# A change to a kernel

A Trainium2 kernel in raw Bass. Each change is traced through the code before it is run; then its result is given, and at the end why.

## The inputs

From the reference program:

~~~python
kernel_name = 'mk_sandwich_d2_jaxref_r8_8b0e7a'
~~~

The reference program's inputs, by name, type and shape:

~~~text
L0_attn_hidden_states: float32 [8, 256, 128]
L0_attn_Wq: float32 [128, 128]
L0_attn_bq: float32 [128]
L0_attn_Wqa: float32 [128, 16]
L0_attn_bqa: float32 [16]
L0_attn_Wk: float32 [128, 128]
L0_attn_bk: float32 [128]
L0_attn_Wka: float32 [128, 16]
L0_attn_bka: float32 [16]
L0_attn_Wt: float32 [128, 128]
L0_attn_bt: float32 [128]
L0_ffn_Wqkv: float32 [6, 128, 3072]
L0_ffn_q_scale: float32 [6, 64]
L0_ffn_k_scale: float32 [6, 64]
L0_ffn_Wo: float32 [6, 1024, 128]
L0_ffn_ln_g: float32 [6, 128]
L0_ffn_ln_b: float32 [6, 128]
L0_ffn_W1: float32 [6, 128, 682]
L0_ffn_b1: float32 [6, 682]
L0_ffn_W2: float32 [6, 341, 128]
L0_ffn_b2: float32 [6, 128]
L1_attn_W_left: float32 [256, 128]
L1_attn_conv_w: float32 [256, 1, 4]
L1_attn_conv_b: float32 [256]
L1_attn_W_delta: float32 [256, 256]
L1_attn_b_delta: float32 [256]
L1_attn_W_B: float32 [16, 256]
L1_attn_W_C: float32 [16, 256]
L1_attn_A_log: float32 [16]
L1_attn_W_right: float32 [256, 128]
L1_attn_ln_g: float32 [256]
L1_attn_ln_b: float32 [256]
L1_attn_W_out: float32 [128, 256]
L1_ffn_gate_w: float32 [128, 8]
L1_ffn_w1: float32 [8, 128, 512]
L1_ffn_w2: float32 [8, 512, 128]
~~~

## The kernel

This version passes the check below. Parts that the changes do not touch are left out, as marked.

~~~python
from contextlib import ExitStack
import numpy as np
import concourse.bass as bass
from concourse import mybir
F32 = mybir.dt.float32
ALU = mybir.AluOpType
ACT = mybir.ActivationFunctionType
AX = mybir.AxisListType
B, S, C = 8, 256, 128
T = B * S
CH = 512
NCH = T // CH
H0, DH0 = 16, 8
DEPTH, HEADS, DH, WIN = 6, 16, 64, 32
INNER = HEADS * DH
NP = HEADS // 2
UNIT = 512
NU = T // UNIT
DI = 341
FB = [(0, 128), (128, 128), (256, DI - 256)]
# ... lines 21 to 23 left out
DN, DS = 256, 16
E8, CAP, HID = 8, 64, 512
ACT_SET = "natural_log_exp_and_others"
def view(buf, col, *pattern, p0=0, rows=128):
    a = buf[p0:p0 + rows, 0:1]
    return bass.AP(a.tensor, a.offset + col, [[a.ap[0][0], rows]] + [list(x) for x in pattern])
class Pool:
# ... lines 31 to 42 left out
    def sb(self, name, cols, rows=128):
        return self.mem.enter_context(self.nc.sbuf_tensor(name, [rows, cols], F32))
    def banks(self, name):
        return [self.mem.enter_context(self.nc.psum_tensor(f"{name}{i}", [128, CH], F32)) for i in range(8)]
# ... lines 47 to 51 left out
        self.eng, self.sem, self.n = eng, sem, 0
# ... lines 53 to 57 left out
    def __init__(self, m, con, tag, scratch=None):
        self.mean, self.cen, self.sq, self.var, self.rs0, self.rs, self.out = con.norm_sems
# ... lines 60 to 97 left out
def additive_attention(nc, io, x, con):
    scale = 1.0 / float(np.sqrt(DH0))
    with Pool(nc) as m:
        wq, wk, wt = m.sb("a_wq", C), m.sb("a_wk", C), m.sb("a_wt", C)
        wqa, wka = m.sb("a_wqa", H0), m.sb("a_wka", H0)
        bias = m.sb("a_bias", 3)
# ... lines 104 to 109 left out
        bank = m.banks("a_bank")
# ... lines 111 to 125 left out
        def _(pe):
# ... lines 127 to 132 left out
            for turn, (src, wgt, done) in enumerate(((q, wqa, s_q), (k, wka, s_mqk))):
                for c in range(NCH):
                    pe.wait_ge(done, c + 1 if turn == 0 else B)
                    pe.matmul(bank[c][0:H0, :], wgt[:, :], src[:, c * CH:(c + 1) * CH],
                              start=True, stop=True).then_inc(s_score, 1)
                for c in range(NCH):
                    pe.wait_ge(s_soft, turn + 1)
# ... lines 140 to 149 left out
        def _(act):
# ... lines 151 to 153 left out
            for c in range(NCH):
                act.wait_ge(s_qmm, c + 1)
                act.activation(q[:, c * CH:(c + 1) * CH], bank[c][:, :], ACT.Identity, bias=bias[:, 0:1]).then_inc(s_q, 1)
            for c in range(NCH):
                act.wait_ge(s_kmm, c + 1)
                act.activation(k[:, c * CH:(c + 1) * CH], bank[4 + c][:, :], ACT.Identity, bias=bias[:, 1:2]).then_inc(s_k, 1)
            for turn in range(2):
                act.wait_ge(s_soft0, turn + 1)
                act.activation(w[:, :], w[:, :], ACT.Exp).then_inc(s_exp, 1)
            for b in range(B):
                if b == 0:
                    act.wait_ge(s_dve_pooled, 2)
                act.activation(h[:, b * S:(b + 1) * S], q[:, b * S:(b + 1) * S], ACT.Copy,
                               scale=pool_k[:, b:b + 1]).then_inc(s_wv, 1)
            n2.scalar(act, bank, con.eps)
        @block.vector
        def _(dve):
# ... lines 171 to 175 left out
            for turn, (src, pooled) in enumerate(((q, pool_q), (k, pool_k))):
                for c in range(NCH):
                    dve.wait_ge(s_score, turn * NCH + c + 1)
# ... lines 179 to 181 left out
                dve.tensor_tensor(w3, w3, view(mx, 0, [1, B], [0, S], rows=H0), ALU.subtract).then_inc(s_soft0, 1)
                dve.wait_ge(s_exp, turn + 1)
                step(dve.tensor_reduce(sm[:, :], w3, AX.X, ALU.add))
                step(dve.reciprocal(rc[:, :], sm[:, :]))
                dve.tensor_tensor(w3, w3, view(rc, 0, [1, B], [0, S], rows=H0), ALU.mult).then_inc(s_soft, 1)
                for c in range(NCH):
                    dve.wait_ge(s_wide, turn * NCH + c + 1)
# ... lines 189 to 194 left out
                dve.wait_ge(s_dve_pooled, turn + 1)
                if turn == 0:
                    dve.wait_ge(s_k, NCH)
                    for b in range(B):
                        dve.tensor_scalar(k[:, b * S:(b + 1) * S], k[:, b * S:(b + 1) * S], pool_q[:, b:b + 1],
                                          None, ALU.mult).then_inc(s_mqk, 1)
                    dve.wait_ge(s_mqk, B)
            for c in range(NCH):
                dve.wait_ge(s_tmm, c + 1)
                dve.scalar_tensor_tensor(out=prod[:, c * CH:(c + 1) * CH], in0=bank[c][:, :], scalar=bias[:, 2:3],
                                         in1=q[:, c * CH:(c + 1) * CH], op0=ALU.add, op1=ALU.add).then_inc(s_y, 1)
# ... lines 206 to 209 left out
            dve.tensor_tensor(x[:, :], x[:, :], h[:, :], ALU.add).then_inc(s_x, 1)
def need(eng, sem, value):
    if not isinstance(value, int) or value > 0:
        eng.wait_ge(sem, value)
def norm_block(nc, m, tag, con, ps, src, dst, add_to=None, scratch=None):
    n = Norm(m, con, tag, scratch)
    banks = [view(ps, k * CH, [1, CH]) for k in range(8)]
    s_add = m.sem(f"{tag}_added")
    with nc.Block() as block:
        @block.tensor
        def _(pe):
            n.tensor(pe, con.ones, banks, src, lambda c: None)
        @block.scalar
        def _(act):
            nc.scalar.preload_act_table_set(ACT_SET)
            n.scalar(act, banks, con.eps)
        @block.vector
        def _(dve):
            n.vector_centre(dve, banks, src)
            n.vector_scale(dve, dst)
            if add_to is not None:
                dve.wait_ge(n.out, n.n + NCH)
                dve.tensor_tensor(add_to[:, :], add_to[:, :], dst[:, :], ALU.add).then_inc(s_add, 1)
def local_attention(nc, io, x, con):
    NI = DEPTH * NU
    LAST = NI - 1
    with Pool(nc) as m:
        y = m.sb("y_t", T)
        ps = m.mem.enter_context(nc.psum_tensor("f_ps", [128, 8 * CH], F32))
        wq, wk, wv, wo = (m.sb(f"f_{n}", INNER) for n in ("wq", "wk", "wv", "wo"))
        w1, w2 = m.sb("f_w1", 2 * DI), m.sb("f_w2", 3 * C)
        cols = m.sb("f_cols", DEPTH * 13)
        fcol = m.sb("f_fcol", 9)
        base_c, base_s = m.sb("f_basec", 2 * S), m.sb("f_bases", 2 * S)
        tab_c, tab_s = m.sb("f_tabc", 2 * S), m.sb("f_tabs", 2 * S)
        same_head, ident = m.sb("f_same", C), m.sb("f_ident", C)
        mask, halves = m.sb("f_mask", 4 * 64), m.sb("f_halves", 2)
        xs = m.sb("f_xs", UNIT)
        v = m.sb("f_v", 8 * CH)
        raw, sq, shuf, rot, rn = (m.sb(f"f_{n}", 2 * UNIT) for n in ("raw", "sq", "shuf", "rot", "rn"))
        KOFF = UNIT + WIN
        qk = [m.sb(f"f_qk{b}", KOFF + UNIT) for b in range(2)]
        s = [m.sb(f"f_s{b}", UNIT) for b in range(2)]
        mx, sm, rc = m.sb("f_max", 8), m.sb("f_sum", 8), m.sb("f_rcp", 8)
        ptz = m.sb("f_ptz", 8 * 96)
        o = m.sb("f_o", NP * UNIT)
        norm_block(nc, m, "f_ln1", con, ps, x, y, scratch=(o, v))
# ... lines 257 to 266 stand in the diff
                  (halves[:, :], io["k_halves"])]
        n_const = 16 * len(consts)
        body = ExitStack()
        block = body.enter_context(nc.Block())
# ... lines 271 to 281 stand in the diff
                sp.dma_start(w1[:, :], io["f_w1"][r]).then_inc(sem["w1"], 16)
                need(sp, sem["w2_mm"], t)
                sp.dma_start(w2[:, :], io["f_w2"][r]).then_inc(sem["w2"], 16)
            load(sp, sem["const"], consts)
            weights(0, 0)
            with sp.Fori(1, DEPTH) as r:
                weights(r, r * NU)
# ... lines 289 to 328 stand in the diff
                        keys = (view(t, KOFF + WIN * w, [-WIN, 2], [1, WIN], p0=64 * h, rows=64) if w % 2 == 0
                                else view(t, KOFF + WIN * (w - 1), [1, 2 * WIN], p0=64 * h, rows=64))
                        mm = pe.matmul(view(ps, (4 + h) * CH + (w // 4) * 64, [1, 64], p0=WIN * (w % 4), rows=WIN),
                                       t[64 * h:64 * h + 64, WIN * w:WIN * w + WIN], keys, start=True, stop=True)
# ... lines 333 to 349 stand in the diff
                        mm = pe.matmul(view(ps, 7 * CH + 64 * p, [1, n], p0=64 * h, rows=64),
                                       v[64 * h:64 * h + 64, p * CH + 64 * j:p * CH + 64 * j + 64],
# ... lines 352 to 422 stand in the diff
                need(act, sem["straight"], i * 8 + j)
                act.activation(view(raw, 0, [UNIT, 2], [1, UNIT]), bank(0, 2), ACT.Copy).then_inc(sem["raw"], 1)
                need(act, sem["raw"], i * 8 + j + 1)
                need(act, sem["n_mm"], i * 8 + j)
                act.activation(sq[:, :], raw[:, :], ACT.Square).then_inc(sem["sq"], 1)
# ... lines 428 to 440 stand in the diff
                act.activation(view(ptz, 64, [96, 7], [1, 32]), view(ps, 6 * CH + 64, [64, 7], [1, 32]), ACT.Copy,
# ... lines 442 to 494 stand in the diff
                need(pool, sem["raw"], i * 8 + j + 1)
                need(pool, sem["tab"], i + 1)
                need(pool, sem["qk"], i * 8 + j)
                pool.tensor_tensor(view(rot, 0, [S, 4], [1, S]), view(raw, 0, [S, 4], [1, S]),
                                   view(tab_c, 0, [S, 2], [0, 2], [1, S]), ALU.mult).then_inc(sem["straight"], 1)
# ... lines 500 to 512 stand in the diff
                dve.tensor_scalar(to[0:64, :], y[0:64, bass.ds(unit * UNIT, UNIT)], 1.0, None, ALU.mult)
                for b in range(2):
                    mm = dve.tensor_scalar(to[64:128, b * S + 1:b * S + S], y[64:128, bass.ds(unit * UNIT + b * S, S - 1)],
                                           1.0, None, ALU.mult)
                mm.then_inc(done, 1)
            def tables(i):
                need(dve, sem["straight"], i * 8)
                need(dve, sem["turned"], i * 8)
                for k in range(2):
                    for tab, base, n in ((tab_c, base_c, 0), (tab_s, base_s, 1)):
                        ins = dve.tensor_scalar(tab[:, k * S:k * S + S], base[:, k * S:k * S + S],
                                                cols[:, bass.ds((i // NU) * 13 + (2 * k + n), 1)], None, ALU.mult)
                ins.then_inc(sem["tab"], 1)
            def rotate(i, j):
                need(dve, sem["raw"], i * 8 + j + 1)
                need(dve, sem["rot"], i * 8 + j)
                dve.sem_inc(sem["ahead"], 1)
                dve.stream_shuffle(shuf[:, :], raw[:, :], [(p + 16) % 32 for p in range(32)]).then_inc(sem["shuf"], 1)
                need(dve, sem["shuf"], i * 8 + j + 1)
                need(dve, sem["tab"], i + 1)
                dve.tensor_tensor(view(shuf, 0, [S, 4], [1, S]), view(shuf, 0, [S, 4], [1, S]),
                                  view(tab_s, 0, [S, 2], [0, 2], [1, S]), ALU.mult).then_inc(sem["turned"], 1)
            def normalise(i, j):
                need(dve, sem["rot"], i * 8 + j + 1)
                need(dve, sem["rn"], i * 8 + j + 1)
                dve.scalar_tensor_tensor(out=view(qk[j % 2], 0, [KOFF, 2], [1, UNIT]), in0=view(rn, 0, [UNIT, 2], [1, UNIT]),
                                         scalar=1e12, in1=view(rot, 0, [UNIT, 2], [1, UNIT]),
                                         op0=ALU.min, op1=ALU.mult).then_inc(sem["qk"], 1)
# ... lines 541 to 548 stand in the diff
                dve.tensor_reduce(mx[:, :], view(t, 0, [64, 8], [1, 64]), AX.X, ALU.max).then_inc(sem["max"], 1)
                need(dve, sem["max"], i * 8 + j + 1)
                dve.tensor_tensor(view(t, 0, [64, 8], [1, 64]), view(t, 0, [64, 8], [1, 64]), view(mx, 0, [1, 8], [0, 64]),
                                  ALU.subtract).then_inc(sem["shift"], 1)
            def soft_b(i, j):
                t = s[j % 2]
                need(dve, sem["exp"], i * 8 + j + 1)
                dve.tensor_reduce(sm[:, :], view(t, 0, [64, 8], [1, 64]), AX.X, ALU.add).then_inc(sem["sum"], 1)
                need(dve, sem["sum"], i * 8 + j + 1)
                dve.reciprocal(rc[:, :], sm[:, :]).then_inc(sem["rcp"], 1)
# ... lines 559 to 606 stand in the diff
            for t in (xs, xs2):
                dve.memset(view(t, 0, [S, 2], [1, 1], p0=64, rows=64), 0.0)
            for t in qk:
# ... lines 610 to 625 stand in the diff
    BF16 = mybir.dt.bfloat16
    K = DN // 128
    with Pool(nc) as m:
        ps = m.mem.enter_context(nc.psum_tensor("s_ps", [128, 8 * CH], F32))
        wl, wr = m.sb("s_wl", DN), m.sb("s_wr", DN)
        wd, wbc, wo = m.sb("s_wd", K * DN), m.sb("s_wbc", K * 2 * DS), m.sb("s_wo", K * C)
        cols = m.sb("s_cols", K * 8)
        alog, aneg, ae, al = (m.sb(f"s_{n}", DS) for n in ("alog", "aneg", "ae", "al"))
        ones2 = m.sb("s_ones2", C)
        z = m.sb("s_z", T)
        left, xl, gate, delta, dx = (m.sb(f"s_{n}", K * T) for n in ("left", "xl", "gate", "delta", "dx"))
        bc, res = m.sb("s_bc", T, rows=32), m.sb("s_res", T, rows=32)
        parts = m.mem.enter_context(nc.sbuf_tensor("s_parts", [96, T], BF16))
        bc_part = m.mem.enter_context(nc.sbuf_tensor("s_bcpart", [32, T], BF16))
        pick = m.mem.enter_context(nc.sbuf_tensor("s_pick", [96, 2 * DS * C], BF16))
        decay = [m.sb(f"s_decay{k}", T) for k in range(K)]
        st = [m.sb(f"s_state{k}", T) for k in range(K)]
        ysum = m.sb("s_ysum", K * T)
        bank = lambda k, n=1, rows=128: view(ps, k * CH, [1, n * CH], rows=rows)
        norm_block(nc, m, "s_ln1", con, ps, x, z, scratch=(left, xl))
        sem = {n: m.sem("s_" + n) for n in (
            "load pick left_mm left conv xl right_mm gate dpre_mm dpre dabs dexp dlog dsum bc_mm bc split a_in a0 a1 a2 zero dx "
            "b_mm c_mm decay drive scan out acc seen step prod mean cen sq var lv rstd nrm aff o_mm o").split()}
        D0 = K
        loads = [(wl[:, :], io["s_wl"]), (wr[:, :], io["s_wr"]), (wd[:, :], io["s_wd"]), (wbc[:, :], io["s_wbc"]),
                 (wo[:, :], io["s_wo"]), (cols[:, :], io["s_cols"]), (alog[:, :], io["s_alog"]),
                 (ones2[:, :], io["k_ones2"]), (dx[0:96, :], io["k_pick"])]
# ... lines 653 to 656 left out
        def _(sp):
            load(sp, sem["load"], loads)
        @block.tensor
        def _(pe):
# ... lines 661 to 671 left out
            for k in range(K):
                for c in range(NCH):
                    pe.wait_ge(sem["gate"], 4 * k + c + 1)
# ... lines 675 to 695 left out
            for c in range(NCH):
# ... lines 697 to 699 left out
                mm.then_inc(sem["mean"], 1)
            for c in range(NCH):
                pe.wait_ge(sem["sq"], K * (c + 1))
# ... lines 703 to 705 left out
                mm.then_inc(sem["var"], 1)
# ... lines 707 to 713 left out
        def _(act):
# ... lines 715 to 717 left out
            act.activation(ae[:, :], ae[:, :], ACT.Exp, scale=-1.0).then_inc(sem["a1"], 1)
            act.wait_ge(sem["a1"], 1)
            act.activation(al[:, :], ae[:, :], ACT.Ln, bias=1.0).then_inc(sem["a2"], 1)
            act.activation(pick[:, :], dx[0:96, :], ACT.Copy).then_inc(sem["pick"], 1)
            for n in range(8):
                act.wait_ge(sem["left_mm"], n + 1)
                act.activation(left[:, n * CH:n * CH + CH], bank(n), ACT.Copy).then_inc(sem["left"], 1)
            for n in range(8):
                act.wait_ge(sem["right_mm"], n + 1)
                act.activation(gate[:, n * CH:n * CH + CH], bank(n), ACT.Silu).then_inc(sem["gate"], 1)
# ... lines 728 to 730 left out
            for k in range(K):
# ... lines 732 to 734 left out
                act.activation(left[:, k * T:k * T + T], left[:, k * T:k * T + T], ACT.Exp, scale=-1.0).then_inc(sem["dexp"], 1)
                act.wait_ge(sem["dexp"], k + 1)
                act.activation(left[:, k * T:k * T + T], left[:, k * T:k * T + T], ACT.Ln, bias=1.0).then_inc(sem["dlog"], 1)
            act.wait_ge(sem["a_in"], 3)
            act.wait_ge(sem["dx"], K)
            act.wait_ge(sem["zero"], 1)
            nc.scalar.preload_act_table_set(ACT_SET)
            with act.Fori(0, DS) as n:
                for k in range(K):
                    act.wait_ge(sem["scan"], n * K + k - K + D0 + 1)
                    act.sem_inc(sem["seen"], 1)
                    act.activation(view(decay[k], 1, [S, B], [1, S - 1]), view(delta, k * T + 1, [S, B], [1, S - 1]),
                                   ACT.Exp, scale=aneg[:, bass.ds(n, 1)]).then_inc(sem["decay"], 1)
# ... lines 748 to 750 left out
                    act.wait_ge(sem["cen"], K * c + k + 1)
                    act.activation(left[:, a], ysum[:, a], ACT.Square).then_inc(sem["sq"], 1)
            for c in range(NCH):
                a = slice(c * CH, c * CH + CH)
                act.wait_ge(sem["var"], c + 1)
# ... lines 756 to 758 left out
            for c in range(NCH):
                for k in range(K):
                    a = slice(k * T + c * CH, k * T + c * CH + CH)
                    act.wait_ge(sem["nrm"], K * c + k + 1)
                    act.activation(ysum[:, a], ysum[:, a], ACT.Identity, scale=cols[:, 8 * k + 6:8 * k + 7],
                                   bias=cols[:, 8 * k + 7:8 * k + 8]).then_inc(sem["aff"], 1)
# ... lines 765 to 771 left out
            pool.memset(ysum[:, :], 0.0).then_inc(sem["zero"], 1)
            pool.wait_ge(sem["zero"], 1)
# ... lines 774 to 845 left out
                dve.wait_ge(sem["mean"], c + 1)
                for k in range(K):
                    a = slice(k * T + c * CH, k * T + c * CH + CH)
                    dve.tensor_tensor(ysum[:, a], ysum[:, a], bank(c), ALU.subtract).then_inc(sem["cen"], 1)
# ... lines 850 to 853 left out
                    dve.wait_ge(sem["sq"], K * c + k + 1)
# ... lines 855 to 857 left out
def experts(nc, io, x, con):
    BE, HB = B * E8, HID // 128
    with Pool(nc) as m:
        ps = m.mem.enter_context(nc.psum_tensor("e_ps", [128, 8 * CH], F32))
        gate, ident, iota = m.sb("e_gate", E8), m.sb("e_ident", C), m.sb("e_iota", CAP)
# ... lines 863 to 865 left out
        row, mark, slot = (m.sb(f"e_{n}", S, rows=BE) for n in ("row", "mark", "slot"))
# ... lines 867 to 871 left out
        w1, w2 = ([m.sb(f"e_{n}{b}", HID) for b in range(2)] for n in ("w1", "w2"))
        h = [m.sb(f"e_h{b}", HB * CH) for b in range(2)]
        yout = m.sb("e_y", E8 * CH)
        bank = lambda k, n=CH, col=0, rows=128: view(ps, k * CH + col, [1, n], rows=rows)
# ... lines 876 to 879 left out
        sem = {n: m.sem("e_" + n) for n in names}
# ... lines 881 to 911 left out
            pe.wait_ge(sem["slot"], 2)
# ... lines 913 to 928 left out
                    mm.then_inc(sem["gather"], 1)
# ... lines 930 to 946 left out
                                  start=True, stop=True).then_inc(sem["h_mm"], 1)
# ... lines 948 to 973 left out
                    act.wait_ge(sem["gather"], b + 1)
# ... lines 975 to 983 left out
                        act.wait_ge(sem["h_mm"], (g * 2 + b) * HB + k + 1)
# ... lines 985 to 997 left out
                    pool.wait_ge(sem["gather"], 2 * g + 2)
# ... lines 999 to 1030 left out
            dve.tensor_tensor(slot[:, :], slot[:, :], mark[:, :], ALU.mult).then_inc(sem["slot"], 1)
            dve.wait_ge(sem["slot"], 1)
            dve.tensor_scalar(slot[:, :], slot[:, :], -1.0, None, ALU.add).then_inc(sem["slot"], 1)
# ... lines 1034 to 1051 left out
class Constants:
    def __init__(self, nc, ctx, io):
# ... lines 1054 to 1056 left out
        def sb(name, cols, rows=128):
            return ctx.enter_context(nc.sbuf_tensor(name, [rows, cols], F32))
        self.ones = sb("k_ones", C)
        self.head8 = sb("k_head8", C, rows=H0)
        self.eps_t = sb("k_eps", 1)
        self.eps = self.eps_t[:, 0:1]
# ... lines 1063 to 1065 left out
def sandwich(nc, io, out, stages=4, first=1):
    with ExitStack() as sems, ExitStack() as ctx:
        x = ctx.enter_context(nc.sbuf_tensor("x_t", [128, T], F32))
        con = Constants(nc, ctx, io)
# ... lines 1070 to 1094 left out
def constants():
# ... lines 1096 to 1101 left out
    half = np.arange(0, DH, 2, dtype=f)
# ... lines 1103 to 1110 left out
    for name, t in (("k_cos", np.cos(freqs)), ("k_sin", np.sin(freqs) * sign)):
        qk = np.concatenate([(t * xscale).T[order], (t * (f(1.0) / xscale)).T[order]], 1)
# ... lines 1113 to 1116 left out
    seen = np.where(own, c % WIN <= i, c % WIN >= i)
# ... lines 1118 to 1127 left out
def arrange(i):
# ... lines 1129 to 1141 left out
    w2 = np.zeros((DEPTH, 3, 128, C), np.float32)
    b1 = np.zeros((DEPTH, 2, 3, 128), np.float32)
    b1_in = np.asarray(i["L0_ffn_b1"]).reshape(DEPTH, 2, DI)
    for f, (f0, n) in enumerate(FB):
# ... lines 1146 to 1148 left out
    cols = np.zeros((128, DEPTH, 13), np.float32)
# ... lines 1150 to 1156 left out
    def rows(w):
# ... lines 1158 to 1169 left out
def kernel(**inputs):
# ... lines 1171 to 1174 left out
    io = {n: nc.dram_tensor("in_" + n, a.shape, mybir.dt.from_np(a.dtype), kind="ExternalInput").ap() for n, a in arrays.items()}
# ... lines 1176 to 1179 left out
~~~

## The check

Each version is built for the chip and then run in the instruction-level simulator with its race detector on. The run must end, and the outputs must be finite and agree with the reference within bounds. A version can fail by a data race, a semaphore race, a deadlock, NaN or inf, wrong values, a read of memory that it has not written, or a refusal by the build. The simulator fills memory that was never written with NaN and refuses most reads of bytes that still belong to an earlier tile.

## Change 1, to the kernel above

~~~diff
--- before.py
+++ after.py
@@ -257,10 +257,23 @@
         xs2, cen, sq2, xn = (m.sb(f"f_{n}", UNIT) for n in ("xs2", "cen", "sq2", "xn"))
         gate, hid = m.sb("f_gate", 3 * UNIT), m.sb("f_hid", 3 * UNIT)
         sem = {n: m.sem("f_" + n) for n in (
-            "const wv wqk wo w1 w2 zero xs v_mm v a_mm raw sq n_mm ln rn shuf turned straight rot qk s_mm masked max "
+            "const wv0 wv1 wqk0 wqk1 wo w1 w2 zero xs v_mm v a_mm raw sq n_mm ln rn shuf turned straight rot qk s_mm masked max "
             "shift exp sum rcp p t_mm ptz pv_mm o wo_mm y1 xs2 mean cen sq2 var ln2 rs2 scaled xn g_mm gelu h_mm hid "
             "w2_mm y2 fcol tab seen ahead").split()}
         Y0, H0_, G0 = NU, 1, 1
+        GBANK = (2, 0, 1)
+        def iterations(eng, slot):
+            for j in range(5, 8):
+                slot(-1, j, False, True, False)
+            for j in range(8):
+                slot(0, j, True, True, False)
+            with eng.Fori(1, LAST) as i:
+                for j in range(8):
+                    slot(i, j, True, True, True)
+            for j in range(8):
+                slot(LAST, j, True, False, True)
+            for j in range(8):
+                slot(NI, j, False, False, True)
         bank = lambda k, n=1: view(ps, k * CH, *([[CH, n]] if n > 1 else []), [1, CH])
         consts = [(cols[:, :], io["f_cols"]), (base_c[:, :], io["k_cos"]), (base_s[:, :], io["k_sin"]),
                   (same_head[:, :], io["k_same"]), (ident[:, :], io["k_ident"]), (mask[:, :], io["k_mask"]),
@@ -271,11 +284,12 @@
         @block.sync
         def _(sp):
             def weights(r, t):
-                need(sp, sem["v_mm"], t * 8)
-                sp.dma_start(wv[:, :], io["f_wv"][r]).then_inc(sem["wv"], 16)
-                need(sp, sem["a_mm"], t * 8)
-                sp.dma_start(wq[:, :], io["f_wq"][r]).then_inc(sem["wqk"], 16)
-                sp.dma_start(wk[:, :], io["f_wk"][r]).then_inc(sem["wqk"], 16)
+                for k, half in enumerate((slice(0, CH), slice(CH, INNER))):
+                    need(sp, sem["a_mm"], t * 8 - (4 if k == 0 else 0))
+                    sp.dma_start(wq[:, half], io["f_wq"][r][:, half]).then_inc(sem[f"wqk{k}"], 16)
+                    sp.dma_start(wk[:, half], io["f_wk"][r][:, half]).then_inc(sem[f"wqk{k}"], 16)
+                    need(sp, sem["v_mm"], t * 8 - (4 if k == 0 else 0))
+                    sp.dma_start(wv[:, half], io["f_wv"][r][:, half]).then_inc(sem[f"wv{k}"], 16)
                 need(sp, sem["wo_mm"], t)
                 sp.dma_start(wo[:, :], io["f_wo"][r]).then_inc(sem["wo"], 16)
                 need(sp, sem["h_mm"], t * 3)
@@ -289,40 +303,34 @@
         @block.tensor
         def _(pe):
             def gather(sm_, value):
-                pe.wait_ge(sm_, value)
-                pe.sem_inc(sem["seen"], 1)
-            def values(i, lo, hi):
-                if lo == 0:
-                    need(pe, sem["xs"], i + 1)
-                    need(pe, sem["wv"], (i // NU) * 16 + 16)
-                for p in range(lo, hi):
-                    need(pe, sem["ln"], i * 8) if p < 2 else need(pe, sem["v"], i * 8 + p - 1)
-                    for h in range(2):
-                        mm = pe.matmul(view(ps, (2 + p % 2) * CH, [1, CH], p0=64 * h, rows=64),
-                                       xs[:, 64 * p:64 * p + 64], view(wv, 64 * h, [128, 8], [1, 64]),
-                                       start=True, stop=True)
-                    mm.then_inc(sem["v_mm"], 1)
+                if not isinstance(value, int) or value > 0:
+                    pe.wait_ge(sm_, value)
+                    pe.sem_inc(sem["seen"], 1)
+            def values(i, q):
+                need(pe, sem["xs"], i + 1)
+                need(pe, sem[f"wv{q // 4}"], (i // NU) * 16 + 16)
+                need(pe, sem["v"], i * 8 + q)
+                if q == 7:
+                    need(pe, sem["ln2"], i)
+                if q == 0:
+                    need(pe, sem["gelu"], i * 3 - 6 + 1 + G0)
+                pe.matmul(bank(2), xs[:, 128 * (q % 4):128 * (q % 4) + 128], wv[:, CH * (q // 4):CH * (q // 4) + CH],
+                          start=True, stop=True).then_inc(sem["v_mm"], 1)
             def project(i, j):
+                need(pe, sem["xs"], i + 1)
+                need(pe, sem[f"wqk{j // 4}"], (i // NU) * 32 + 32)
                 if j == 0:
-                    need(pe, sem["xs"], i + 1)
-                    need(pe, sem["wqk"], (i // NU) * 32 + 32)
-                if j == 1:
-                    need(pe, sem["hid"], i * 3 + H0_)
-                need(pe, sem["raw"], i * 8 + j)
+                    need(pe, sem["gelu"], i * 3 - 6 + 3 + G0)
+                need(pe, sem["ln"], i * 8 + j)
                 pe.matmul(bank(0), wq[:, 128 * j:128 * j + 128], xs[:, :], start=True, stop=True)
                 pe.matmul(bank(1), wk[:, 128 * j:128 * j + 128], xs[:, :], start=True, stop=True).then_inc(sem["a_mm"], 1)
             def norms(i, j):
                 need(pe, sem["sq"], i * 8 + j + 1)
-                need(pe, sem["v"], i * 8 + 8) if j == 0 else need(pe, sem["ln"], i * 8 + j)
-                pe.matmul(bank(2), same_head[:, :], sq[:, 0:UNIT], start=True, stop=True)
-                pe.matmul(bank(3), same_head[:, :], sq[:, UNIT:], start=True, stop=True).then_inc(sem["n_mm"], 1)
+                pe.matmul(bank(0), same_head[:, :], sq[:, 0:UNIT], start=True, stop=True)
+                pe.matmul(bank(1), same_head[:, :], sq[:, UNIT:], start=True, stop=True).then_inc(sem["n_mm"], 1)
             def scores(i, j):
                 gather(sem["qk"], i * 8 + j + 1)
-                if j == 0:
-                    gather(sem["hid"], i * 3 + H0_)
-                    gather(sem["gelu"], i * 3 + G0)
-                else:
-                    gather(sem["masked"], i * 8 + j)
+                gather(sem["masked"], i * 8 + j)
                 t = qk[j % 2]
                 for w in range(UNIT // WIN):
                     for h in range(2):
@@ -333,17 +341,15 @@
                 mm.then_inc(sem["s_mm"], 1)
             def turn(i, j):
                 need(pe, sem["p"], i * 8 + j + 1)
-                need(pe, sem["y2"], i + Y0) if j == 0 else need(pe, sem["ptz"], i * 8 + j)
+                need(pe, sem["ptz"], i * 8 + j)
                 for t in range(4):
                     mm = pe.transpose(view(ps, 6 * CH + 128 * t, [1, 128]), s[j % 2][:, 128 * t:128 * t + 128], ident[:, :])
                 mm.then_inc(sem["t_mm"], 1)
             def mix(i, j):
                 gather(sem["ptz"], i * 8 + j + 1)
-                if j == 0:
-                    gather(sem["v"], i * 8 + 8)
-                    gather(sem["gelu"], i * 3 + G0)
-                else:
-                    gather(sem["o"], i * 8 + j)
+                gather(sem["o"], i * 8 + j)
+                if j % 4 == 0:
+                    gather(sem["v"], i * 8 + j + 4)
                 for p in range(8):
                     n = 96 if p < 7 else 64
                     for h in range(2):
@@ -352,71 +358,99 @@
                                        ptz[64 * h:64 * h + 64, 96 * p:96 * p + n],
                                        start=(p == 0), stop=(p == 7), skip_group_check=True)
                 mm.then_inc(sem["pv_mm"], 1)
-            def main(i):
-                for j in range(NP):
-                    if j < NP - 1:
-                        project(i, j + 1)
-                    if j:
-                        turn(i, j - 1)
-                    scores(i, j)
-                    if j < NP - 1:
-                        norms(i, j + 1)
-                    if j:
-                        mix(i, j - 1)
-                turn(i, NP - 1)
-                mix(i, NP - 1)
-            def tail(i, last):
-                if not last:
-                    values(i + 1, 0, 4)
-                need(pe, sem["o"], i * 8 + 8)
-                need(pe, sem["wo"], (i // NU) * 16 + 16)
-                need(pe, sem["masked"], i * 8 + 8)
-                for j in range(NP):
-                    mm = pe.matmul(bank(4), wo[:, 128 * j:128 * j + 128], o[:, UNIT * j:UNIT * j + UNIT],
+            def wo_part(i, lo, hi):
+                need(pe, sem["o"], i * 8 + hi)
+                if lo == 0:
+                    need(pe, sem["wo"], (i // NU) * 16 + 16)
+                    need(pe, sem["y2"], i + Y0)
+                for j in range(lo, hi):
+                    mm = pe.matmul(bank(3), wo[:, 128 * j:128 * j + 128], o[:, UNIT * j:UNIT * j + UNIT],
                                    start=(j == 0), stop=(j == NP - 1))
-                mm.then_inc(sem["wo_mm"], 1)
-                if not last:
-                    values(i + 1, 4, 8)
+                if hi == NP:
+                    mm.then_inc(sem["wo_mm"], 1)
+            def mean(i):
                 need(pe, sem["xs2"], i + 1)
-                pe.matmul(bank(5), con.ones[:, :], xs2[:, :], start=True, stop=True).then_inc(sem["mean"], 1)
-                if not last:
-                    project(i + 1, 0)
+                pe.matmul(bank(3), con.ones[:, :], xs2[:, :], start=True, stop=True).then_inc(sem["mean"], 1)
+            def variance(i, run):
                 need(pe, sem["sq2"], i + 1)
-                pe.matmul(bank(4), con.ones[:, :], sq2[:, :], start=True, stop=True).then_inc(sem["var"], 1)
-                if not last:
-                    norms(i + 1, 0)
-                need(pe, sem["xn"], i + 1)
-                need(pe, sem["w1"], (i // NU) * 16 + 16)
-                need(pe, sem["ptz"], i * 8 + 8)
+                if run:
+                    need(pe, sem["v"], i * 8 + 8 + 7)
+                pe.matmul(bank(2), con.ones[:, :], sq2[:, :], start=True, stop=True).then_inc(sem["var"], 1)
+            def gate_mm(i, f):
+                if f == 0:
+                    need(pe, sem["xn"], i + 1)
+                    need(pe, sem["w1"], (i // NU) * 16 + 16)
+                f0, n = FB[f]
+                pe.matmul(view(ps, GBANK[f] * CH, [1, CH], rows=n), w1[:, DI + f0:DI + f0 + n], xn[:, :],
+                          start=True, stop=True).then_inc(sem["g_mm"], 1)
+            def hid_mm(i, f):
+                if f:
+                    need(pe, sem["hid"], i * 3 + f + H0_)
+                f0, n = FB[f]
+                pe.matmul(view(ps, 3 * CH, [1, CH], rows=n), w1[:, f0:f0 + n], xn[:, :],
+                          start=True, stop=True).then_inc(sem["h_mm"], 1)
+            def w2_mm(i):
+                need(pe, sem["w2"], (i // NU) * 16 + 16)
+                need(pe, sem["hid"], i * 3 + 3 + H0_)
                 for f, (f0, n) in enumerate(FB):
-                    pe.matmul(view(ps, (6, 7, 5)[f] * CH, [1, CH], rows=n), w1[:, DI + f0:DI + f0 + n], xn[:, :],
-                              start=True, stop=True).then_inc(sem["g_mm"], 1)
-                need(pe, sem["raw"], i * 8 + 8 + (0 if last else 1))
-                for f, (f0, n) in enumerate(FB):
-                    pe.matmul(view(ps, (4, 0, 1)[f] * CH, [1, CH], rows=n), w1[:, f0:f0 + n], xn[:, :],
-                              start=True, stop=True).then_inc(sem["h_mm"], 1)
-                need(pe, sem["w2"], (i // NU) * 16 + 16)
-                for f, (f0, n) in enumerate(FB):
-                    need(pe, sem["hid"], i * 3 + f + 1 + H0_)
-                    mm = pe.matmul(bank(6), w2[0:n, f * C:f * C + C], hid[0:n, f * UNIT:f * UNIT + UNIT],
+                    mm = pe.matmul(bank(3), w2[0:n, f * C:f * C + C], hid[0:n, f * UNIT:f * UNIT + UNIT],
                                    start=(f == 0), stop=(f == 2))
                 mm.then_inc(sem["w2_mm"], 1)
+            def slot(i, j, run, more, before):
+                k = i - 1
+                has, u, a = (run, i, j + 2) if j < 6 else (more, i + 1, j - 6)
+                had1, u1, b1 = (run, i, j - 1) if j >= 1 else (before, k, 7)
+                had2, u2, b2 = (run, i, j - 2) if j >= 2 else (before, k, j + 6)
+                if run:
+                    scores(i, j)
+                if before and j == 2:
+                    wo_part(k, 6, 8)
+                if before and j == 6:
+                    need(pe, sem["ln"], i * 8 + 8 if run else 0)
+                    gate_mm(k, 1)
+                    gate_mm(k, 2)
+                if j == 6 and had2:
+                    mix(u2, b2)
+                if j == 6 and had1:
+                    turn(u1, b1)
+                if has:
+                    project(u, a)
+                    values(u, a)
+                if j != 6 and had2:
+                    mix(u2, b2)
+                if before and j < 2:
+                    wo_part(k, 3 * j, 3 * j + 3)
+                if before and j == 3:
+                    mean(k)
+                if before and j == 4:
+                    variance(k, run)
+                if before and j == 6:
+                    hid_mm(k, 1)
+                if before and j == 7:
+                    hid_mm(k, 2)
+                if j != 6 and had1:
+                    turn(u1, b1)
+                if has:
+                    norms(u, a)
+                if before and j == 5:
+                    gate_mm(k, 0)
+                    hid_mm(k, 0)
+                if before and j == 7:
+                    w2_mm(k)
             pe.wait_ge(sem["const"], n_const)
             pe.wait_ge(sem["zero"], 1)
-            values(0, 0, 8)
-            project(0, 0)
-            norms(0, 0)
-            with pe.Fori(0, LAST) as i:
-                main(i)
-                tail(i, False)
-            main(LAST)
-            tail(LAST, True)
+            iterations(pe, slot)
         @block.scalar
         def _(act):
-            def value_copy(i, p):
-                need(act, sem["v_mm"], i * 8 + p + 1)
-                need(act, sem["pv_mm"], i * 8)
-                act.activation(v[:, p * CH:p * CH + CH], bank(2 + p % 2), ACT.Copy).then_inc(sem["v"], 1)
+            def value_copy(i, q):
+                need(act, sem["v_mm"], i * 8 + q + 1)
+                if q % 4 == 0:
+                    need(act, sem["pv_mm"], i * 8 - 4 + q)
+                for r in range(2):
+                    for h in range(2):
+                        ins = act.activation(view(v, (2 * (q % 4) + r) * CH + 256 * (q // 4), [64, 4], [1, 64], p0=64 * h, rows=64),
+                                             view(ps, 2 * CH + 64 * h, [128, 4], [1, 64], p0=64 * r, rows=64), ACT.Copy)
+                ins.then_inc(sem["v"], 1)
             def raw_copy(i, j):
                 need(act, sem["a_mm"], i * 8 + j + 1)
                 need(act, sem["shuf"], i * 8 + j)
@@ -428,13 +462,12 @@
             def inverse_norm(i, j):
                 need(act, sem["n_mm"], i * 8 + j + 1)
                 need(act, sem["qk"], i * 8 + j)
-                act.activation(view(rn, 0, [UNIT, 2], [1, UNIT]), bank(2, 2), ACT.Ln, scale=float(2.0 ** 20)).then_inc(sem["ln"], 1)
+                act.activation(view(rn, 0, [UNIT, 2], [1, UNIT]), bank(0, 2), ACT.Ln, scale=float(2.0 ** 20)).then_inc(sem["ln"], 1)
                 need(act, sem["ln"], i * 8 + j + 1)
                 act.activation(rn[:, :], rn[:, :], ACT.Exp, scale=-0.5, bias=con.lift).then_inc(sem["rn"], 1)
             def spread(i, j):
                 need(act, sem["t_mm"], i * 8 + j + 1)
-                if j:
-                    need(act, sem["pv_mm"], i * 8 + j)
+                need(act, sem["pv_mm"], i * 8 + j)
                 act.activation(view(ptz, 32, [96, 8], [1, 32]), view(ps, 6 * CH + 32, [64, 8], [1, 32]), ACT.Copy)
                 act.activation(view(ptz, 0, [96, 8], [1, 32]), view(ps, 6 * CH, [64, 8], [1, 32]), ACT.Copy,
                                scale=halves[:, 0:1])
@@ -442,53 +475,53 @@
                                scale=halves[:, 1:2]).then_inc(sem["ptz"], 1)
             def out_copy(i, j):
                 need(act, sem["pv_mm"], i * 8 + j + 1)
+                if j == 0:
+                    need(act, sem["wo_mm"], i)
                 act.activation(o[:, UNIT * j:UNIT * j + UNIT], bank(7), ACT.Copy).then_inc(sem["o"], 1)
-            def main(i):
-                nc.scalar.preload_act_table_set(ACT_SET)
-                for j in range(NP):
-                    if j < NP - 1:
-                        raw_copy(i, j + 1)
-                    if j:
-                        spread(i, j - 1)
-                    if j < NP - 1:
-                        inverse_norm(i, j + 1)
+            def gelu(i, f):
+                n = FB[f][1]
+                need(act, sem["g_mm"], i * 3 + f + 1)
+                act.activation(gate[0:n, f * UNIT:f * UNIT + UNIT], view(ps, GBANK[f] * CH, [1, CH], rows=n),
+                               ACT.Gelu, bias=fcol[0:n, 5 + f:6 + f]).then_inc(sem["gelu"], 1)
+            def slot(i, j, run, more, before):
+                k = i - 1
+                has, u, a = (run, i, j + 2) if j < 6 else (more, i + 1, j - 6)
+                had1, u1, b1 = (run, i, j - 1) if j >= 1 else (before, k, 7)
+                had2, u2, b2 = (run, i, j - 2) if j >= 2 else (before, k, j + 6)
+                if j == 0:
+                    nc.scalar.preload_act_table_set(ACT_SET)
+                if before and j == 5:
+                    need(act, sem["scaled"], k + 1)
+                    act.activation(xn[:, :], xn[:, :], ACT.Identity, scale=fcol[:, 0:1], bias=fcol[:, 1:2]).then_inc(sem["xn"], 1)
+                if before and j == 6:
+                    gelu(k, 1)
+                    gelu(k, 2)
+                    nc.scalar.preload_act_table_set(ACT_SET)
+                if has:
+                    raw_copy(u, a)
+                if run:
                     need(act, sem["shift"], i * 8 + j + 1)
                     act.activation(s[j % 2][:, :], s[j % 2][:, :], ACT.Exp, scale=8.0).then_inc(sem["exp"], 1)
-                    if j:
-                        out_copy(i, j - 1)
-                spread(i, NP - 1)
-                out_copy(i, NP - 1)
-            def tail(i, last):
-                if not last:
-                    for p in range(8):
-                        value_copy(i + 1, p)
-                need(act, sem["cen"], i + 1)
-                act.activation(sq2[:, :], cen[:, :], ACT.Square).then_inc(sem["sq2"], 1)
-                if not last:
-                    raw_copy(i + 1, 0)
-                need(act, sem["var"], i + 1)
-                act.activation(sq2[:, :], bank(4), ACT.Ln, bias=con.eps).then_inc(sem["ln2"], 1)
-                need(act, sem["ln2"], i + 1)
-                act.activation(sq2[:, :], sq2[:, :], ACT.Exp, scale=-0.5).then_inc(sem["rs2"], 1)
-                need(act, sem["scaled"], i + 1)
-                act.activation(xn[:, :], xn[:, :], ACT.Identity, scale=fcol[:, 0:1], bias=fcol[:, 1:2]).then_inc(sem["xn"], 1)
-                if not last:
-                    inverse_norm(i + 1, 0)
-                for f, (f0, n) in enumerate(FB):
-                    need(act, sem["g_mm"], i * 3 + f + 1)
-                    act.activation(gate[0:n, f * UNIT:f * UNIT + UNIT], view(ps, (6, 7, 5)[f] * CH, [1, CH], rows=n),
-                                   ACT.Gelu, bias=fcol[0:n, 5 + f:6 + f]).then_inc(sem["gelu"], 1)
-            nc.scalar.preload_act_table_set(ACT_SET)
+                if has:
+                    value_copy(u, a)
+                if had2:
+                    out_copy(u2, b2)
+                if had1:
+                    spread(u1, b1)
+                if before and j == 4:
+                    need(act, sem["cen"], k + 1)
+                    act.activation(sq2[:, :], cen[:, :], ACT.Square).then_inc(sem["sq2"], 1)
+                if has:
+                    inverse_norm(u, a)
+                if before and j == 4:
+                    need(act, sem["var"], k + 1)
+                    act.activation(sq2[:, :], bank(2), ACT.Ln, bias=con.eps).then_inc(sem["ln2"], 1)
+                    need(act, sem["ln2"], k + 1)
+                    act.activation(sq2[:, :], sq2[:, :], ACT.Exp, scale=-0.5).then_inc(sem["rs2"], 1)
+                if before and j == 5:
+                    gelu(k, 0)
             act.wait_ge(sem["const"], n_const)
-            for p in range(8):
-                value_copy(0, p)
-            raw_copy(0, 0)
-            inverse_norm(0, 0)
-            with act.Fori(0, LAST) as i:
-                main(i)
-                tail(i, False)
-            main(LAST)
-            tail(LAST, True)
+            iterations(act, slot)
         @block.gpsimd
         def _(pool):
             def straight(i, j):
@@ -500,13 +533,11 @@
                 need(pool, sem["straight"], i * 8 + j + 1)
                 need(pool, sem["turned"], i * 8 + j + 1)
                 pool.tensor_tensor(rot[:, :], rot[:, :], shuf[:, :], ALU.add).then_inc(sem["rot"], 1)
-            straight(0, 0)
-            with pool.Fori(0, LAST) as i:
-                for j in range(1, NP):
-                    straight(i, j)
-                straight(i + 1, 0)
-            for j in range(1, NP):
-                straight(LAST, j)
+            def slot(i, j, run, more, before):
+                has, u, a = (run, i, j + 2) if j < 6 else (more, i + 1, j - 6)
+                if has:
+                    straight(u, a)
+            iterations(pool, slot)
         @block.vector
         def _(dve):
             def shift_in(to, unit, done):
@@ -541,8 +572,7 @@
             def soft_a(i, j):
                 t = s[j % 2]
                 need(dve, sem["s_mm"], i * 8 + j + 1)
-                if j >= 2:
-                    need(dve, sem["t_mm"], i * 8 + j - 1)
+                need(dve, sem["t_mm"], i * 8 + j - 1)
                 dve.tensor_tensor(view(t, 0, [64, 2], [128, 4], [1, 64]), view(ps, 4 * CH, [CH, 2], [64, 4], [1, 64]),
                                   view(mask, 0, [0, 2], [64, 4], [1, 64]), ALU.add).then_inc(sem["masked"], 1)
                 need(dve, sem["masked"], i * 8 + j + 1)
@@ -559,48 +589,58 @@
                 need(dve, sem["rcp"], i * 8 + j + 1)
                 dve.tensor_tensor(view(t, 0, [64, 8], [1, 64]), view(t, 0, [64, 8], [1, 64]), view(rc, 0, [1, 8], [0, 64]),
                                   ALU.mult).then_inc(sem["p"], 1)
-            def main(i, last):
-                for j in range(NP):
-                    if j < NP - 1:
-                        rotate(i, j + 1)
+            def hidden(i, f):
+                n = FB[f][1]
+                need(dve, sem["h_mm"], i * 3 + f + 1)
+                need(dve, sem["gelu"], i * 3 + f + 1 + G0)
+                dve.scalar_tensor_tensor(out=hid[0:n, f * UNIT:f * UNIT + UNIT], in0=view(ps, 3 * CH, [1, CH], rows=n),
+                                         scalar=fcol[0:n, 2 + f:3 + f], in1=gate[0:n, f * UNIT:f * UNIT + UNIT],
+                                         op0=ALU.add, op1=ALU.mult).then_inc(sem["hid"], 1)
+            def slot(i, j, run, more, before):
+                k = i - 1
+                has, u, a = (run, i, j + 2) if j < 6 else (more, i + 1, j - 6)
+                next1, u1, a1 = (run, i, j + 1) if j < 7 else (more, i + 1, 0)
+                ycol = y[:, bass.ds((k % NU) * UNIT, UNIT)] if before else None
+                if run:
                     soft_a(i, j)
-                    if j < NP - 1:
-                        normalise(i, j + 1)
+                if before and j == 6:
+                    hidden(k, 0)
+                if before and j == 7:
+                    hidden(k, 2)
+                if next1:
+                    normalise(u1, a1)
+                if j == 6 and more:
+                    tables(i + 1)
+                if has:
+                    rotate(u, a)
+                if before and j == 6:
+                    hidden(k, 1)
+                if run:
                     soft_b(i, j)
-                    if j == NP - 2 and not last:
-                        need(dve, sem["a_mm"], i * 8 + 8)
-                        need(dve, sem["y2"], i + 1 - NU + 1 + Y0)
-                        shift_in(xs, (i + 1) % NU, sem["xs"])
-            def tail(i, last):
-                u = (i % NU) * UNIT
-                ycol = y[:, bass.ds(u, UNIT)]
-                need(dve, sem["wo_mm"], i + 1)
-                dve.tensor_tensor(ycol, ycol, bank(4), ALU.add).then_inc(sem["y1"], 1)
-                need(dve, sem["y1"], i + 1)
-                shift_in(xs2, i % NU, sem["xs2"])
-                need(dve, sem["gelu"], i * 3 + G0)
-                dve.tensor_scalar(fcol[:, :], cols[:, bass.ds((i // NU) * 13 + 4, 9)], 1.0, None, ALU.mult).then_inc(sem["fcol"], 1)
-                need(dve, sem["mean"], i + 1)
-                need(dve, sem["xs2"], i + 1)
-                dve.tensor_tensor(cen[:, :], xs2[:, :], bank(5), ALU.subtract).then_inc(sem["cen"], 1)
-                if not last:
-                    tables(i + 1)
-                    rotate(i + 1, 0)
-                need(dve, sem["rs2"], i + 1)
-                need(dve, sem["fcol"], i + 1)
-                dve.tensor_tensor(xn[:, :], cen[:, :], sq2[:, :], ALU.mult).then_inc(sem["scaled"], 1)
-                if not last:
-                    normalise(i + 1, 0)
-                for f, (f0, n) in enumerate(FB):
-                    need(dve, sem["h_mm"], i * 3 + f + 1)
-                    need(dve, sem["gelu"], i * 3 + f + 1 + G0)
-                    dve.scalar_tensor_tensor(out=hid[0:n, f * UNIT:f * UNIT + UNIT],
-                                             in0=view(ps, (4, 0, 1)[f] * CH, [1, CH], rows=n),
-                                             scalar=fcol[0:n, 2 + f:3 + f], in1=gate[0:n, f * UNIT:f * UNIT + UNIT],
-                                             op0=ALU.add, op1=ALU.mult).then_inc(sem["hid"], 1)
-                need(dve, sem["w2_mm"], i + 1)
-                dve.scalar_tensor_tensor(out=ycol, in0=bank(6), scalar=fcol[:, 8:9], in1=ycol,
-                                         op0=ALU.add, op1=ALU.add).then_inc(sem["y2"], 1)
+                if before and j == 2:
+                    need(dve, sem["wo_mm"], k + 1)
+                    dve.tensor_tensor(ycol, ycol, bank(3), ALU.add).then_inc(sem["y1"], 1)
+                    need(dve, sem["y1"], k + 1)
+                    shift_in(xs2, k % NU, sem["xs2"])
+                if before and j == 3:
+                    need(dve, sem["gelu"], k * 3 + G0)
+                    dve.tensor_scalar(fcol[:, :], cols[:, bass.ds((k // NU) * 13 + 4, 9)], 1.0, None, ALU.mult).then_inc(sem["fcol"], 1)
+                    need(dve, sem["mean"], k + 1)
+                    need(dve, sem["xs2"], k + 1)
+                    dve.tensor_tensor(cen[:, :], xs2[:, :], bank(3), ALU.subtract).then_inc(sem["cen"], 1)
+                if before and j == 4:
+                    need(dve, sem["rs2"], k + 1)
+                    need(dve, sem["fcol"], k + 1)
+                    dve.tensor_tensor(xn[:, :], cen[:, :], sq2[:, :], ALU.mult).then_inc(sem["scaled"], 1)
+                if before and j == 7:
+                    need(dve, sem["w2_mm"], k + 1)
+                    dve.scalar_tensor_tensor(out=ycol, in0=bank(3), scalar=fcol[:, 8:9], in1=ycol,
+                                             op0=ALU.add, op1=ALU.add).then_inc(sem["y2"], 1)
+                if j == 5 and more:
+                    need(dve, sem["a_mm"], (i + 1) * 8)
+                    need(dve, sem["v_mm"], (i + 1) * 8)
+                    need(dve, sem["y2"], i + 2 - NU + Y0)
+                    shift_in(xs, (i + 1) % NU, sem["xs"])
             dve.sem_inc(sem["y2"], Y0)
             dve.sem_inc(sem["hid"], H0_)
             dve.sem_inc(sem["gelu"], G0)
@@ -610,16 +650,8 @@
                 mm = dve.memset(t[:, UNIT:KOFF], 0.0)
             mm.then_inc(sem["zero"], 1)
             dve.wait_ge(sem["zero"], 1)
-            shift_in(xs, 0, sem["xs"])
             dve.wait_ge(sem["const"], n_const)
-            tables(0)
-            rotate(0, 0)
-            normalise(0, 0)
-            with dve.Fori(0, LAST) as i:
-                main(i, False)
-                tail(i, False)
-            main(LAST, True)
-            tail(LAST, True)
+            iterations(dve, slot)
         body.close()
         norm_block(nc, m, "f_ln2", con, ps, y, o[:, T:2 * T], add_to=x, scratch=(o, v))
 def state_space(nc, io, x, con):
~~~

### Trace

1. The hunks, in order.
- Names: `wv`/`wqk` become `wv0 wv1 wqk0 wqk1`. `GBANK = (2, 0, 1)` and a driver `iterations` are added.
- Sync: `weights` loads wq, wk, wv in 512-column halves, waiting on `a_mm`/`v_mm` at `t*8-4` and `t*8`.
- PE: `values` uses bank 2 only, `project` and `norms` banks 0/1, wo/mean/hid/w2 bank 3, `variance` bank 2, gates banks 2, 0, 1. All move into `slot`.
- ACT: `value_copy` (four activations per q), `inverse_norm` from banks 0/1, `gelu`, `out_copy` with a `wo_mm` wait, and `slot`.
- Pool: `straight` runs two heads ahead.
- DVE: `hidden`, an unconditional `t_mm` wait in `soft_a`, and `slot`. The first shift and tables move into unit -1.

2. Driver, first trips. `slot(-1, 5..7, False, True, False)`: DVE at j=5 waits `y2 >= (-1)+2-4+4 = 1`. `dve.sem_inc(sem["y2"], Y0)` with Y0 = 4 meets that, so unit 0 is shifted into xs. At j=6 PE issues project(0,0), values(0,0), norms(0,0), and DVE tables(0), rotate(0,0). At j=7 DVE does normalise(0,0) and rotate(0,1). The gelu waits evaluate to -2 and -4 and are skipped by `need`. The start closes.

3. Activation table. Does unit -1 run Ln and Exp without a preload, since the preload is at j == 0? `norm_block` preloads `ACT_SET` just before, and no Gelu comes between. Later, gelu(k,0) ends slot 5, gelu(k,1) and gelu(k,2) open slot 6, and `preload_act_table_set(ACT_SET)` follows. Closed.

4. Weight halves. For t = 4, `a_mm >= 28` means project(3,3) is complete, so columns 0 to 511 are free. `a_mm >= 32` frees the rest. Each half of wqk gets two DMAs, 32 per depth, and the wait is `(i // NU) * 32 + 32` on that half's own semaphore. wv gets 16. The waits are for the full count of each load. The w1 reload waits `h_mm >= 12`, met at unit 4 slot 7, and w1 is next read at unit 5 slot 5. No cycle.

5. Does the steady slot deadlock? Take i=1, j=3.
- PE scores(3) needs qk 12, from normalise(1,3) in DVE slot 2.
- project(1,5) needs ln 13, from ACT slot 2.
- ACT raw_copy(5) needs shuf and straight 13, both from slot 2. Exp needs shift from DVE slot 3, which needs s_mm, already issued.
- norms(5) needs sq. inverse_norm(5) needs qk 13, from normalise(1,4) in DVE slot 3.
- DVE rotate(5) needs raw 14, from ACT slot 3.

All waits point backwards. In slot 6 PE runs gate_mm(k,1) and gate_mm(k,2) before project(i+1,0), and ACT runs those gelus first. No cycle there.

6. Banks 0 and 1. norms overwrites project's result after `sq`, whose input raw was copied out first. project waits `ln i*8+j`. gate_mm(k,1) and gate_mm(k,2) in slot 6 wait `ln i*8+8`, the read by inverse_norm(i,7). project(i+1,0) waits `gelu >= 3(i+1)-6+3+1 = 3i+1`, which is G0 plus 3(i-1) plus 3. Closed.

7. Bank 3. wo_part(k,0..) waits `y2 >= k+Y0`. `mean` waits xs2, after y1 read the bank. hid_mm(k,0) follows xn, which descends from cen. hid_mm f=1, 2 wait `hid` counts 3k+2 and 3k+3, the previous reads. w2_mm waits all three. Closed.

8. Bank 2, variance and values. In slot 4 values(i,6) is issued. `variance` waits `v >= k*8+15 = i*8+7`, so value_copy(i,6) has read the bank. In slot 5 values(i,7) has `if q == 7: need(pe, sem["ln2"], i)`, so the variance read is over. At slot 6 values(i+1,0) waits `gelu >= 3i-1`, which is gelu(i-1,0). Closed for those three turns.

9. Bank 2, gate_mm(k,0). In slot 5 PE order is: scores(i,5), project(i,7), values(i,7) into bank 2, mix(i,3), turn(i,4), norms(i,7), then `gate_mm(k, 0)` into `GBANK[0]` = bank 2. What orders it after value_copy(i,7), which reads `view(ps, 2 * CH + 64 * h, ...)`? That copy raises v to i*8+8; for i=1, k=0 this is 16.

Waits that PE meets between values(1,7) and the gate:
- mix(1,3): ptz 12 and o 11, from ACT slot 4. Its `j % 4 == 0` wait does not apply.
- turn(1,4): p 13, from DVE slot 4; ptz 12.
- norms(1,7): sq 16.
- gate_mm(0,0): xn 1 and w1 16.

10. Do sq 16 or xn 1 imply v 16? ACT slot 5 order is: xn activation, raw_copy(1,7) which raises raw and sq, Exp for s, then value_copy(1,7), out_copy, spread, inverse_norm, gelu(0,0). Both xn and sq are raised by instructions in front of value_copy. The Exp in between also waits `shift` 14 from DVE. Thus PE may issue the gate matmul while value_copy is still queued.

11. Could an earlier wait carry it? v 15 is waited by values(1,7) itself, for q=6. The first PE wait on v that reaches 16 is mix(1,4) in slot 6, `gather(sem["v"], i * 8 + j + 4)` = 16, after the gate. No path exists. The matmul writes bank 2, `start=True`, all 128 rows of FB[0], against four unordered ACT reads of the same bank. The Trainium skill's PSUM page says any two engines on one bank and quadrant need a semaphore. Its overview says engines synchronise only through semaphores.

12. The place is met for i = 1 in the loop, every loop trip, and at LAST. i = NI escapes, since no values(i,7) exists there.

13. Remaining places. `v` halves: value_copy q=0 waits pv_mm i*8-4 and q=4 waits i*8, matching the heads that mix reads. `o` column 0 is rewritten after `wo_mm >= i`. xs is shifted after a_mm and v_mm reach (i+1)*8. `soft_a` waits t_mm i*8+j-1 before reusing s[j%2]. These close.

14. Weighing: no deadlock, operand refusal or unwritten read was found, and units -1 and 0 run cleanly. The missing edge between value_copy(i,7) and gate_mm(i-1,0) on bank 2 exists on every schedule and is likely to be an actual overlap or overwrite, as Exp and its DVE wait delay the copy. The race detector should report it in loop trip i=1 before output values are compared. Wrong values for head pair 7's v are the consequence if it were not caught.

Verdict before the run: it fails with a data race (chance of passing: 6 in 100).

### Result

The version deadlocked.

~~~text
DeadlockException: Deadlock detected!
simulate(): machine quiescent with 5 timeline(s) still parked — deadlock:
  Core 0: PE waits for ACT, ACT waits for PE.
  The program has branches, so an instruction said to be still to come may never run.
  Core 0: PE is stuck at I-1583 (RegisterAlu, just before kernel.py:378): f_sq2 (Sem166) is 0 and must be >= 1. ACT I-2952 (Activation, kernel.py:513) would add 1, but comes 4 instructions after I-2947, where ACT is stuck; 2 more instructions would add to it.
  Core 0: ACT is stuck at I-2947 (EventSemaphore, just before kernel.py:471): f_t_mm (Sem157) is 11 and must be >= 12. PE I-1271 (Matmult, kernel.py:346) adds 1 on each pass of its loop, and PE is stuck in that loop at I-1583; 16 more instructions would add to it.
  Core 0: SP is stuck at I-6006 (FusedRegOps, just before kernel.py:289): f_a_mm (Sem138) is 15 and must be >= 28. PE I-1211 (Matmult, kernel.py:326) adds 1 on each pass of its loop, and PE is stuck in that loop at I-1583; 13 more instructions would add to it.
  Core 0: DVE is stuck at I-3908 (EventSemaphore, just before kernel.py:634): f_rs2 (Sem169) is 0 and must be >= 1. ACT I-2961 (Activation, kernel.py:520) would add 1, but comes 9 instructions after I-2947, where ACT is stuck; 2 more instructions would add to it.
  Core 0: PL is stuck at I-3420 (EventSemaphore, just before kernel.py:531): f_raw (Sem139) is 15 and must be >= 16. ACT I-2809 (Activation, kernel.py:458) adds 1 on each pass of its loop, and ACT is stuck in that loop at I-2947; 13 more instructions would add to it.
~~~

## Trying a fix

At i=1, j=4, PE is in `variance(k, run)` at `sq2 >= 1`; `f_sq2` is 0. ACT, which would add that 1, is in `spread(1, 3)` at `t_mm >= 12`; `f_t_mm` is 11. The change's ACT `slot` puts `spread(u1, b1)` before the Square, while its PE `slot` puts `variance(k, run)` before `turn(u1, b1)`, the twelfth turn. Each engine waits for a later instruction of the other; DVE on rs2, Pool on raw and SP on a_mm only follow. A repair must issue the turn first. Moving variance behind it does so and leaves ACT's order alone. The bank 2 race of trace steps 9 to 12 lies one slot later: `gate_mm(k, 0)` needs `v >= i * 8 + 8` when a unit runs. That wait is added too.

~~~diff
--- before.py
+++ after.py
@@ -423,6 +423,4 @@
                 if before and j == 3:
                     mean(k)
-                if before and j == 4:
-                    variance(k, run)
                 if before and j == 6:
                     hid_mm(k, 1)
@@ -431,7 +429,10 @@
                 if j != 6 and had1:
                     turn(u1, b1)
+                if before and j == 4:
+                    variance(k, run)
                 if has:
                     norms(u, a)
                 if before and j == 5:
+                    need(pe, sem["v"], i * 8 + 8 if run else 0)
                     gate_mm(k, 0)
                     hid_mm(k, 0)
~~~

`turn(1, 3)` needs only p 12 and ptz 11, both from slot 3, so spread and the Square can follow, then variance, norms and the Ln. The new v wait counts value_copy(i, 7), whose input PE issues before it: values(i, 7). Unit NI has no such copy and skips the wait. Slots 5 to 7 and the last unit show no further cycle. The risk is a hidden race in later slots that the deadlock kept from running. Chance of passing: 83 in 100.

The patched version passed the check.

The run confirms that the two edits together end the deadlock and pass the race detector; it was not made on a chip. The order is cured. The added v wait was not tested alone, so the bank 2 race is shown only by the printed lines. Given up are the variance matmul ahead of turn(k+1, 3) and a gate matmul that could start before value_copy(i, 7). Moving ACT's Square ahead of `spread` is another place to break the cycle (not run), so the sentence above that a repair must issue the turn first is too strong.

## Why change 1 failed

The rule: when two in-order engines exchange results within one slot, neither may wait for a result that the other produces behind a wait on the first engine's later work.

The kernel before the change kept it by having a separate `tail` after `main`: all spreads of the unit preceded the Square, and all turns preceded the `var` matmul.

Bank 2 has a second rule. A matmul into a bank needs an edge from another engine's last read of the same bank and quadrants, and `xn` is raised in front of value_copy(i, 7). Before the change, the gates used banks 6, 7 and 5, and the value copies banks 2 and 3.

A chip would hang at the first fault too: each engine runs its own instruction stream, and the Trainium skill's hang page lists unsatisfiable semaphore waits as a cause.

The trace in hindsight. Step 5 went wrong. It traced only i=1, j=3 and then wrote "All waits point backwards". At j=4 the branch `if before and j == 4` adds a same-slot exchange between PE and ACT. Step 8 visited `variance` in that very slot but tested only its `v` wait, and did not follow `sq2` to its producer. Listing both queues for slot 4 would have shown the crossing. The claim in step 14 that no deadlock was found rests on this gap.

The bank 2 finding of steps 9 to 11 lies in slot 5, which neither PE nor ACT reaches in the failing run, so step 14's claim that it would be reported first is wrong. By the printed waits the edge is missing, and the patched version supplies it. No run shows the race itself. Step 14 also misnames what would be damaged: `values(i, 7)` multiplies `xs` columns 384 to 511 by the second half of `wv`, and `value_copy` stores the result for chunks `p` 6 and 7 of head pairs 4 to 7, not for head pair 7 alone.

To carry over. When work of one unit is interleaved into numbered slots of the next, write out each engine's order for every slot that has its own `j ==` branch, and check that no wait's producer sits behind a wait on the first engine's later work.
